# A change to a kernel

A Trainium2 kernel in Tile for eight cores. Each change is traced through the code before it is run; then its result is given, and at the end why.

## The inputs

From the reference program:

~~~python
kernel_name = 'mk_adj_preln_d1_adj_512_30dd0a'
_drawn_inputs = setup_float32
def setup_float32(seed: int = 0):
    np.random.seed(seed)
    _w = jnp.asarray
    def _rec_inputs():
        import jax
        import jax.numpy as jnp
        _gk = jax.random.key(0)
        x = -0.0002928 + 1 * jax.random.normal(jax.random.fold_in(_gk, 1), (16, 1024, 512), jnp.float32)
        _a = jax.random.bernoulli(jax.random.fold_in(_gk, 2), 0.03125, (1024, 1024))
        _af = _a.astype(jnp.float32)
        adj = _af
        return x, adj
    x, adj = _rec_inputs()
    def _L0_gnn_setup():
        import jax, jax.numpy as jnp
        import numpy as np
        B, N, D, H = (4, 2048, 512, 8)
        HD = D // H
        key = jax.random.key(0)
        ks = jax.random.split(key, 10)
        x = jax.random.normal(ks[0], (B, N, D), dtype=jnp.float32)
        adj = (jax.random.uniform(ks[1], (N, N)) < 0.1).astype(jnp.float32)
        s = 1.0 / np.sqrt(D)
        Wq = jax.random.normal(ks[2], (D, D), dtype=jnp.float32) * s
        Wk = jax.random.normal(ks[3], (D, D), dtype=jnp.float32) * s
        Wv = jax.random.normal(ks[4], (D, D), dtype=jnp.float32) * s
        Wo = jax.random.normal(ks[5], (D, D), dtype=jnp.float32) * s
        bq = jnp.zeros((D,), jnp.float32)
        bk = jnp.zeros((D,), jnp.float32)
        bv = jnp.zeros((D,), jnp.float32)
        bo = jnp.zeros((D,), jnp.float32)
        return {'x': x, 'adj': adj, 'Wq': Wq, 'bq': bq, 'Wk': Wk, 'bk': bk, 'Wv': Wv, 'bv': bv, 'Wo': Wo, 'bo': bo}
    _L0_gnn_all = _L0_gnn_setup()
    _L0_gnn_in = {k: v for k, v in _L0_gnn_all.items() if k in ('Wq', 'bq', 'Wk', 'bk', 'Wv', 'bv', 'Wo', 'bo', )}
    del _L0_gnn_all
    return {
        "x": x,
        "adj": adj,
        "L0_gnn_Wq": _L0_gnn_in["Wq"],
        "L0_gnn_bq": _L0_gnn_in["bq"],
        "L0_gnn_Wk": _L0_gnn_in["Wk"],
        "L0_gnn_bk": _L0_gnn_in["bk"],
        "L0_gnn_Wv": _L0_gnn_in["Wv"],
        "L0_gnn_bv": _L0_gnn_in["bv"],
        "L0_gnn_Wo": _L0_gnn_in["Wo"],
        "L0_gnn_bo": _L0_gnn_in["bo"],
    }
def setup_float32(seed=0):
    import zlib
    import numpy as np
    out = dict(_drawn_inputs(seed))
    spreads = {'L0_gnn_bq': (0.0, 0.8),
     'L0_gnn_bk': (0.0, 0.8),
     'L0_gnn_bv': (0.0, 0.1),
     'L0_gnn_bo': (0.0, 0.1)}
    factors = {}
    for name, (base, spread) in spreads.items():
        noise = np.random.default_rng([zlib.crc32(name.encode()), seed]).standard_normal(out[name].shape)
        drawn = base * np.exp(spread * noise) if base else spread * noise
        out[name] = jnp.asarray(drawn.astype(out[name].dtype))
    for name, factor in factors.items():
        out[name] = (out[name] * factor).astype(out[name].dtype)
    return out
def setup_inputs():
    return {k: jnp.asarray(v).astype(jnp.bfloat16) for k, v in setup_float32(0).items()}
~~~

## The kernel

This version passes the check below.

~~~python
from contextlib import ExitStack
from concourse import bass, mybir
from concourse.libnrt import PhysicalAddress, get_dma_mask_from_physical, logical_to_physical_core_id
from concourse.masks import make_identity
AF = mybir.ActivationFunctionType
ALU = mybir.AluOpType
F32 = mybir.dt.float32
BF = mybir.dt.bfloat16
ET = mybir.EngineType
P = 128
H = 8
D = 512
N = 1024
GROUP = [list(range(8))]
def input_shard_spec():
    return {}
SAFE = 8 * 70.0
TINY = 1e-36
class Filler:
    def __init__(self, name, cost, release, deadline, fn, after=()):
        self.name, self.cost, self.release, self.deadline, self.fn, self.after = name, cost, release, deadline, fn, after
        self.slot = None
        self.lead = 2 if name[0] == "t" else 1
def place(fill, ng, load):
    left = list(fill)
    credit = 0
    def ready(f):
        return not any(f in o.after for o in left)
    for g in range(ng - 1, -1, -1):
        credit = min(credit, load) + load
        while True:
            forced = [f for f in left if f.release >= g and f.deadline >= g and ready(f)]
            cand = [f for f in left if f.deadline >= g and ready(f)]
            if forced:
                c = max(forced, key=lambda f: (f.deadline >= 10 ** 5, f.deadline, fill.index(f)))
            elif cand and credit > 0:
                c = max(cand, key=lambda f: (f.release, fill.index(f)))
            else:
                break
            c.slot = g if c.release <= g else c.release
            left.remove(c)
            credit -= c.cost if c.slot == g else 0
            for p in c.after:
                p.deadline = min(p.deadline, c.slot - (c.slot < ng) * p.lead)
    for f in left:
        f.slot = -1
def exact_softmax_path(tc, ins, out, bad):
    nc = tc.nc
    x, adj = ins["x"], ins["adj"]
    with tc.If(bad != 0):
        with tc.sbuf_pool(name="fc", bufs=1) as fc, tc.sbuf_pool(name="fw", bufs=2) as fw, \
                tc.psum_pool(name="fs", bufs=2) as fs, tc.psum_pool(name="fm", bufs=2) as fm:
            idn = fc.tile([P, P], BF, name="f_idn")
            make_identity(nc, idn[:])
            mhalf = fc.tile([P, 1], F32, name="f_mhalf")
            nc.gpsimd.memset(mhalf[:], -0.5)
            W = {}
            bias = {}
            for n in "qkvo":
                W[n] = fc.tile([P, 4, D], BF, name=f"f_W{n}")
                nc.sync.dma_start(out=W[n][:], in_=ins[f"L0_gnn_W{n}"][:, :].rearrange("(c p) d -> p c d", p=P))
                bias[n] = fc.tile([P, D], BF, name=f"f_b{n}")
                nc.sync.dma_start(out=bias[n][:], in_=ins[f"L0_gnn_b{n}"][:].partition_broadcast(P))
            neg = fc.tile([P, 8, N], F32, name="f_neg")
            for i in range(8):
                ab = fw.tile([P, N], BF, name="f_ab", tag="f_p")
                nc.sync.dma_start(out=ab[:], in_=adj[i * P:(i + 1) * P, :])
                nc.vector.tensor_scalar(neg[:, i, :], ab[:], -1.0, 1.0, ALU.mult, ALU.add)
                nc.vector.tensor_scalar(neg[:, i, :], neg[:, i, :], -1e9, None, ALU.mult)
            xt = fc.tile([P, 8, D], BF, name="f_xt")
            hT = fc.tile([P, 4, N], BF, name="f_hT")
            qT = fc.tile([P, 4, N], BF, name="f_qT")
            kT = fc.tile([P, 4, N], BF, name="f_kT")
            V = fc.tile([P, 8, D], BF, name="f_V")
            def flip(dst, src, n):
                w = fm.tile([P, 1024], BF, name="f_w", tag="f_w")
                for c in range(n):
                    nc.tensor.transpose(w[:, c * P:(c + 1) * P], src[:, c * P:(c + 1) * P], idn[:])
                nc.scalar.copy(dst, w[:, 0:n * P].rearrange("p (c k) -> p c k", c=n))
            def linear(n, i):
                w = fm.tile([P, D], F32, name="f_w", tag="f_w")
                for c in range(4):
                    nc.tensor.matmul(w[:], hT[:, c, i * P:(i + 1) * P], W[n][:, c, :], start=(c == 0), stop=(c == 3))
                return w
            with tc.For_i(0, 16, 1) as bi:
                nc.sync.dma_start(out=xt[:], in_=x[bass.ds(bi, 1), :, :].rearrange("o (t p) d -> p (o t) d", p=P))
                for i in range(8):
                    st = fw.tile([P, 6], F32, name="f_st")
                    mv = fw.tile([P, 2], F32, name="f_mv")
                    hn = fw.tile([P, D], BF, name="f_hn")
                    nc.vector.bn_stats(st[:], xt[:, i, :])
                    nc.vector.bn_aggr(mv[:], st[:])
                    nc.vector.tensor_scalar(mv[:, 1:2], mv[:, 1:2], 1e-5, None, ALU.add)
                    nc.gpsimd.tensor_tensor(mv[:, 1:2], mv[:, 1:2], mhalf[:], ALU.pow)
                    nc.vector.tensor_scalar(hn[:], xt[:, i, :], mv[:, 0:1], mv[:, 1:2], ALU.subtract, ALU.mult)
                    nc.vector.tensor_scalar(hn[:], hn[:], 0.0, None, ALU.max)
                    flip(hT[:, :, i * P:(i + 1) * P], hn, 4)
                for i in range(8):
                    for n, dst in (("q", qT), ("k", kT)):
                        r = fw.tile([P, D], BF, name="f_r", tag="f_hn")
                        nc.vector.tensor_tensor(r[:], linear(n, i)[:], bias[n][:], ALU.add)
                        flip(dst[:, :, i * P:(i + 1) * P], r, 4)
                    nc.vector.tensor_tensor(V[:, i, :], linear("v", i)[:], bias["v"][:], ALU.add)
                for i in range(8):
                    at = fw.tile([P, D], BF, name="f_at")
                    for h in range(H):
                        rows, c = slice(64 * (h % 2), 64 * (h % 2) + 64), h // 2
                        s = fs.tile([P, N], F32, name="f_s")
                        for j in range(2):
                            nc.tensor.matmul(s[:, j * 512:j * 512 + 512], qT[rows, c, i * P:(i + 1) * P],
                                             kT[rows, c, j * 512:j * 512 + 512], start=True, stop=True)
                        sc = fw.tile([P, N], F32, name="f_sc")
                        nc.vector.scalar_tensor_tensor(sc[:], s[:], 0.125, neg[:, i, :], ALU.mult, ALU.add)
                        nm = fw.tile([P, 1], F32, name="f_nm")
                        nc.vector.tensor_reduce(nm[:], sc[:], mybir.AxisListType.X, ALU.max)
                        nc.vector.tensor_scalar(sc[:], sc[:], nm[:], None, ALU.subtract)
                        z = fw.tile([P, 1], F32, name="f_z")
                        p = fw.tile([P, N], BF, name="f_p", tag="f_p")
                        nc.scalar.activation(p[:], sc[:], AF.Exp, accum_out=z[:])
                        pT = fw.tile([P, 8, P], BF, name="f_pT")
                        flip(pT[:], p, 8)
                        o = fm.tile([P, 64], F32, name="f_o", tag="f_w")
                        for j in range(8):
                            nc.tensor.matmul(o[:], pT[:, j, :], V[:, j, h * 64:h * 64 + 64],
                                             start=(j == 0), stop=(j == 7))
                        nc.vector.reciprocal(z[:], z[:])
                        nc.vector.tensor_scalar(at[:, h * 64:h * 64 + 64], o[:], z[:], None, ALU.mult)
                    aT = fw.tile([P, 4, P], BF, name="f_aT")
                    flip(aT[:], at, 4)
                    w = fm.tile([P, D], F32, name="f_w", tag="f_w")
                    for c in range(4):
                        nc.tensor.matmul(w[:], aT[:, c, :], W["o"][:, c, :], start=(c == 0), stop=(c == 3))
                    xb = fw.tile([P, D], F32, name="f_xb")
                    nc.gpsimd.tensor_tensor(xb[:], xt[:, i, :], bias["o"][:], ALU.add)
                    r = fw.tile([P, D], BF, name="f_res")
                    nc.vector.tensor_tensor(r[:], w[:], xb[:], ALU.add)
                    nc.sync.dma_start(out=out[bass.ds(bi, 1), i * P:(i + 1) * P, :].rearrange("o p d -> p (o d)"), in_=r[:])
def kernel(tc, ins, outs):
    nc = tc.nc
    x, adj, out = ins["x"], ins["adj"], outs[0]
    units = [(0, 0, 512), (0, 512, 512), (1, 0, 512), (1, 512, 256), (1, 768, 256)]
    NE = 16
    ND = 12
    WARM = 80
    with ExitStack() as es0:
        flg = es0.enter_context(tc.sbuf_pool(name="flg", bufs=1))
        badi = flg.tile([1, 1], mybir.dt.int32, name="badi")
        fast_path(tc, ins, out, units, NE, ND, WARM, badi)
        bad = nc.values_load(badi[0:1, 0:1], min_val=0, max_val=P)
        exact_softmax_path(tc, ins, out, bad)
def fast_path(tc, ins, out, units, NE, ND, WARM, badi):
    nc = tc.nc
    x, adj = ins["x"], ins["adj"]
    with ExitStack() as es:
        cst = es.enter_context(tc.sbuf_pool(name="cst", bufs=1))
        big = es.enter_context(tc.sbuf_pool(name="big", bufs=1))
        ptp = es.enter_context(tc.sbuf_pool(name="ptp", bufs=10))
        drp = es.enter_context(tc.tile_pool(name="drp", bufs=1, space=bass.MemoryType.DRAM))
        wk = es.enter_context(tc.sbuf_pool(name="wk", bufs=4))
        sps = es.enter_context(tc.psum_pool(name="sps", bufs=3))
        wps = es.enter_context(tc.psum_pool(name="wps", bufs=2))
        pid = nc.sync.partition_id()
        idn = cst.tile([P, P], BF, name="idn")
        make_identity(nc, idn[:])
        mhalf = cst.tile([P, 1], F32, name="mhalf")
        nc.gpsimd.memset(mhalf[:], -0.5)
        land = drp.tile([ND, 8, P, D], BF, name="land")
        xt = [big.tile([P, 8, D], BF, name=f"xt{b}", tag=f"xt{b}") for b in range(2)]
        hn = {}
        hT = [big.tile([P, 4, N], BF, name=f"hT{b}", tag=f"hT{b}") for b in range(2)]
        qT = [big.tile([P, 4, N], BF, name=f"qT{b}", tag=f"qT{b}") for b in range(2)]
        kT = [big.tile([P, 4, N], BF, name=f"kT{b}", tag=f"kT{b}") for b in range(2)]
        va = [big.tile([P, 8, H, 65], BF, name=f"va{b}") for b in range(2)]
        adjT = big.tile([P, 8, N], BF, name="adjT")
        W = {n: cst.tile([P, 4, D], BF, name=f"W{n}") for n in "qkvo"}
        bqk = cst.tile([12, P], BF, name="bqk")
        bqkT = cst.tile([P, 12], F32, name="bqkT")
        bvb = cst.tile([P, 4, P], BF, name="bvb")
        cvec = cst.tile([P, D], F32, name="cvec")
        bo = cst.tile([P, D], BF, name="bo")
        def wsrc(n):
            return ins[f"L0_gnn_W{n}"][:, :].rearrange("(c p) d -> p c d", p=P)
        ones = cst.tile([P, 1], BF, name="ones")
        onesm = cst.tile([P, P], BF, name="onesm")
        sel = cst.tile([P, 2], F32, name="sel")
        gates = cst.tile([P, 18], F32, name="gates")
        ak = [cst.tile([P, 4], F32, name=f"ak{b}") for b in range(2)]
        aq0 = cst.tile([P, 2], F32, name="aq0")
        gsc = cst.tile([P, 2], F32, name="gsc")
        ok = cst.tile([P, 4], F32, name="ok")
        nc.gpsimd.memset(onesm[:], 1.0)
        nc.gpsimd.memset(sel[:], 0.0)
        nc.gpsimd.memset(sel[0:64, 0:1], 1.0)
        nc.gpsimd.memset(sel[64:128, 1:2], 1.0)
        nc.gpsimd.memset(gates[:], 1.0)
        okall = cst.tile([P, 8], F32, name="okall")
        land_ok = cst.tile([P, 8], F32, name="land_ok")
        nc.gpsimd.memset(ones[:], 1.0)
        nc.gpsimd.memset(okall[:], 1.0)
        nc.gpsimd.memset(land_ok[:], 1.0)
        myadj = wk.tile([P, N], BF, name="myadj", bufs=1)
        def xsrc(b):
            return x[bass.ds(pid * 2 + b, 1), :, :].rearrange("o n d -> (o n) d")
        nc.scalar.dma_start(out=bqk[0:4, :], in_=ins["L0_gnn_bq"][:].rearrange("(c p) -> c p", p=P))
        nc.scalar.dma_start(out=bqk[4:8, :], in_=ins["L0_gnn_bk"][:].rearrange("(c p) -> c p", p=P))
        nc.scalar.dma_start(out=bqk[8:12, :], in_=ins["L0_gnn_bv"][:].rearrange("(c p) -> c p", p=P))
        xs0 = xsrc(0)
        for i in range(4):
            if i == 2:
                nc.sync.dma_start(out=W["k"][:], in_=wsrc("k"))
                nc.sync.dma_start(out=W["q"][:], in_=wsrc("q"))
            nc.sync.dma_start(out=xt[0][:, 2 * i:2 * i + 2, :],
                              in_=xs0[256 * i:256 * i + 256, :].rearrange("(t p) d -> p t d", p=P))
        nc.sync.dma_start_transpose(out=adjT[:, :, 0:512], in_=adj[0:512, :])
        nc.sync.dma_start(out=W["v"][:], in_=wsrc("v"))
        nc.sync.dma_start(out=bo[:], in_=ins["L0_gnn_bo"][:].partition_broadcast(P))
        nc.sync.dma_start(out=xt[1][:], in_=xsrc(1).rearrange("(t p) d -> p t d", p=P))
        nc.sync.dma_start_transpose(out=adjT[:, :, 512:1024], in_=adj[512:1024, :])
        nc.sync.dma_start(out=W["o"][:], in_=wsrc("o"))
        nc.sync.dma_start(out=myadj[:], in_=adj[bass.ds(pid * P, P), :])
        for b in range(2):
            nc.gpsimd.memset(va[b][:, :, :, 64:65], 1.0)
        rstd = {}
        def ln_stats(b, i2):
            mv = wk.tile([P, 2, 2], F32, name="mv", tag="mv")
            rs = wk.tile([P, 2, 1], F32, name="rs", tag="rs")
            for t in range(2):
                st = wk.tile([P, 6], F32, name="st", tag="st")
                nc.vector.bn_stats(st[:], xt[b][:, 2 * i2 + t, :])
                nc.vector.bn_aggr(mv[:, t, :], st[:])
            nc.vector.tensor_scalar(rs[:], mv[:, :, 1:2], 1e-5, None, ALU.add)
            nc.gpsimd.tensor_tensor(rs[:], rs[:], mhalf[:].unsqueeze(1).to_broadcast([P, 2, 1]), ALU.pow)
            rstd[b, i2] = mv, rs
        def ln_norm(b, i2):
            mv, rs = rstd[b, i2]
            for t in range(2):
                i = 2 * i2 + t
                hn[b, i] = wk.tile([P, D], BF, name="hn", tag="hn", bufs=4)
                nc.vector.tensor_scalar(hn[b, i][:], xt[b][:, i, :], mv[:, t, 0:1], rs[:, t, :],
                                        ALU.subtract, ALU.mult)
        def ln_norm1(i2):
            ln_norm(1, i2)
            for i in (2 * i2, 2 * i2 + 1):
                nc.vector.tensor_scalar(hn[1, i][:], hn[1, i][:], 0.0, None, ALU.max)
                nc.sync.dma_start_transpose(out=hT[1][:, :, i * P:(i + 1) * P], in_=hn[1, i][:])
        def wtile(dt=F32):
            return wps.tile([P, 512 if dt == F32 else 1024], dt, name="w", tag="w")
        def transpose_h(b, i2):
            w = wtile(BF)
            wv = w[:].rearrange("p (t c k) -> p t c k", t=2, c=4)
            for t in range(2):
                for c in range(4):
                    nc.tensor.transpose(wv[:, t, c, :], hn[b, 2 * i2 + t][:, c * P:(c + 1) * P], idn[:])
            o = hT[b][:, :, 256 * i2:256 * i2 + 256].rearrange("p c (t k) -> p t c k", t=2)
            if i2 < 2:
                nc.scalar.activation(o, wv, AF.Relu)
            else:
                nc.vector.tensor_scalar(o, wv, 0.0, None, ALU.max)
        def proj_qk(b, which, c, half):
            dst = qT if which == "q" else kT
            w = wtile()
            for kc in range(4):
                nc.tensor.matmul(w[:], W[which][:, kc, c * P:(c + 1) * P], hT[b][:, kc, half * 512:half * 512 + 512],
                                 start=(kc == 0), stop=(kc == 3))
            o = dst[b][:, c, half * 512:half * 512 + 512]
            if which == "q":
                nc.scalar.activation(o, w[:], AF.Identity, bias=bqkT[:, c:c + 1])
            else:
                nc.scalar.copy(o, w[:])
            return w
        AX = mybir.AxisListType.X
        prods = {}
        def amax(dst, src):
            nc.vector.tensor_reduce(dst, src, AX, ALU.max, apply_absolute_value=True)
        def bound_a(b, pr, half):
            if half == 0:
                amax(ak[b][:, pr:pr + 1], kT[b][:, pr, :])
            aq = wk.tile([P, 1], F32, name="aq", tag="aq")
            amax(aq[:], qT[b][:, pr, half * 512:half * 512 + 512])
            prod(b, pr, aq[:], (b, pr, half))
        def prod(b, pr, aq, key):
            prods[key] = wk.tile([P, 2], BF, name="prod", tag="prod")
            nc.vector.tensor_scalar(prods[key][:], sel[:], ak[b][:, pr:pr + 1], aq, ALU.mult, ALU.mult)
        def gate(key, idx):
            w = wtile()
            nc.tensor.matmul(w[:, 0:2], onesm[:], prods[key][:], start=True, stop=True)
            g2 = wk.tile([P, 2], F32, name="g2", tag="g2")
            nc.vector.tensor_scalar(g2[:], w[:, 0:2], SAFE, None, ALU.is_le, ALU.min, accum_out=gates[:, idx:idx + 1])
        def bound_b(b, pr, half):
            idx = 8 * b + 2 * pr + half
            gate((b, pr, half), idx)
            q = qT[b][:, pr, half * 512:half * 512 + 512]
            nc.vector.tensor_scalar(q, q, gates[:, idx:idx + 1], None, ALU.mult)
        def first_bound(wk_ps, wq_ps):
            amax(ak[0][:, 0:1], wk_ps[:])
            amax(aq0[:, 0:1], wq_ps[:])
            amax(aq0[:, 1:2], bqkT[:, 0:1])
            nc.vector.tensor_tensor(aq0[:, 0:1], aq0[:, 0:1], aq0[:, 1:2], ALU.add)
            prod(0, 0, aq0[:, 0:1], "s0")
            gate("s0", 16)
            nc.vector.tensor_scalar(gsc[:, 0:1], gates[:, 16:17], 0.125, None, ALU.mult)
        def second_bound():
            amax(aq0[:, 1:2], kT[0][:, 0, 512:1024])
            nc.vector.tensor_tensor(ak[0][:, 0:1], ak[0][:, 0:1], aq0[:, 1:2], ALU.max)
            prod(0, 0, aq0[:, 0:1], "s1")
        def second_gate():
            gate("s1", 0)
            nc.vector.tensor_scalar(gsc[:, 1:2], gates[:, 0:1], 0.125, None, ALU.mult)
        def proj_v(b, i):
            w = wtile()
            for kc in range(4):
                nc.tensor.matmul(w[:], hT[b][:, kc, i * P:(i + 1) * P], W["v"][:, kc, :],
                                 start=(kc == 0), stop=(kc == 3))
            nc.scalar.copy(va[b][:, i, :, 0:64], w[:].rearrange("p (h e) -> p h e", h=H))
        pts = {}
        masks = []
        def mask():
            if masks:
                eng, pt, m = masks.pop(0)
                eng.tensor_tensor(pt[:], pt[:], m, ALU.mult)
        attn = {}
        mine = {}
        def s_batch(u, pr, j):
            b, q0, qb = units[u]
            nk = 512 // qb
            for t in range(2):
                s = sps.tile([P, 2, nk, qb], F32, name="s", tag="s")
                pt = ptp.tile([P, 2, nk, qb], BF, name="pt", tag="pt", bufs=20)
                kt0 = (2 * j + t) * nk
                for kk in range(nk):
                    for h in range(2):
                        r = slice(64 * h, 64 * h + 64)
                        nc.tensor.matmul(s[:, h, kk, :], kT[b][r, pr, (kt0 + kk) * P:(kt0 + kk + 1) * P],
                                         qT[b][r, pr, q0:q0 + qb], start=True, stop=True)
                sc = gsc[:, j // 2:j // 2 + 1] if (u, pr) == (0, 0) else 0.125
                nc.scalar.activation(pt[:], s[:], AF.Exp, scale=sc)
                m = adjT[:, kt0:kt0 + nk, q0:q0 + qb].unsqueeze(1).to_broadcast([P, 2, nk, qb])
                eng = nc.gpsimd if j < 2 and t == 0 and (u, pr) != (0, 0) else nc.vector
                masks.append((eng, pt, m))
                pts[u, pr, 2 * j + t] = pt
        def av(u, pr, h):
            b, q0, qb = units[u]
            nk = 512 // qb
            nq = qb // P
            if u not in attn:
                attn[u] = wk.tile([P, nq, D], BF, name="attn", tag="attn", bufs=3)
            w = wtile()
            wv = w[:, 0:nq * 65].rearrange("p (q e) -> p q e", e=65)
            hd = 2 * pr + h
            for qt in range(nq):
                for kt in range(8):
                    pt = pts[u, pr, kt // nk]
                    nc.tensor.matmul(wv[:, qt, :], pt[:, h, kt % nk, qt * P:(qt + 1) * P], va[b][:, kt, hd, :],
                                     start=(kt == 0), stop=(kt == 7))
            rz = wk.tile([P, 4, 1], F32, name="rz", tag="rz")
            nc.vector.tensor_scalar(rz[:, 0:nq, :], wv[:, :, 64:65], TINY, None, ALU.max)
            nc.vector.reciprocal(rz[:, 0:nq, :], rz[:, 0:nq, :])
            nc.vector.tensor_tensor(attn[u][:, :, hd * 64:hd * 64 + 64], wv[:, :, 0:64],
                                    rz[:, 0:nq, :].to_broadcast([P, nq, 64]), ALU.mult)
        def out_bias():
            nc.gpsimd.tensor_copy(bvb[:], bqkT[:, 8:12].unsqueeze(2).to_broadcast([P, 4, P]))
            w = wtile()
            for c in range(4):
                nc.tensor.matmul(w[:], bvb[:, c, :], W["o"][:, c, :], start=(c == 0), stop=(c == 3))
            nc.vector.tensor_tensor(cvec[:], w[:], bo[:], ALU.add)
        def trans_o(u, qt):
            aT = wk.tile([P, 4, P], BF, name="aT", tag="aT", bufs=3)
            w = wtile(BF)
            wv = w[:, 0:512].rearrange("p (c k) -> p c k", c=4)
            for c in range(4):
                nc.tensor.transpose(wv[:, c, :], attn[u][:, qt, c * P:(c + 1) * P], idn[:])
            if u == len(units) - 1:
                nc.scalar.copy(aT[:], wv)
            else:
                nc.vector.tensor_copy(aT[:], wv)
            aTs[u, qt] = aT
        aTs = {}
        def proj_o(u, qt, e):
            b, q0, qb = units[u]
            ti = q0 // P + qt
            mn = big.tile([P, D], BF, name=f"mine{e}")
            xb = wk.tile([P, D], F32, name="xb", tag="xb", bufs=2)
            nc.gpsimd.tensor_tensor(xb[:], xt[b][:, ti, :], cvec[:], ALU.add)
            w = wtile()
            for c in range(4):
                nc.tensor.matmul(w[:], aTs[u, qt][:, c, :], W["o"][:, c, :], start=(c == 0), stop=(c == 3))
            nc.vector.tensor_tensor(mn[:], w[:], xb[:], ALU.add)
            ob = out.rearrange("(r b) (t p) d -> b t r p d", b=2, p=P)[b, ti]
            for arm in tc.SwitchCoreId([ET.Pool, ET.SP], n=256):
                rank = arm.logical % 8
                base = arm.logical - rank
                dst = logical_to_physical_core_id(base, arm.node_id_4)
                sem = cc.sems[e % ND]
                if rank == 0:
                    if e == 0:
                        cc.wait_entry_barrier(synchronizes=[land[:]])
                    if e == ND:
                        cc.wait_entry_barrier(synchronizes=[t[:] for t in land2] + [land_ok[:]])
                    nc.sync.dma_start(out=ob[0], in_=mn[:])
                    tot = 0
                    for r in range(1, 8):
                        src = logical_to_physical_core_id(base + r, arm.node_id_4)
                        tot += bin(get_dma_mask_from_physical(src, arm.pa.phys)).count("1")
                    if e < ND:
                        cc.wait_inc(sem, tot, acquire=[land[e]])
                        nc.sync.dma_start(out=ob[1:8], in_=land[e, 1:8])
                    else:
                        cc.wait_inc(sem, tot, acquire=[land2[e - ND][:]])
                        nc.sync.dma_start(out=ob[1:8].rearrange("r p d -> p r d"), in_=land2[e - ND][:, 1:8])
                else:
                    pa = PhysicalAddress.from_phys(dst, node_id=arm.node_id_4)
                    to = land[e, rank] if e < ND else land2[e - ND][:, rank, :]
                    cc.remote_dma(to, mn[:], remote_sem=sem, pid=pa.pnc, routing_id=pa.rid,
                                  dma_engine_mask=get_dma_mask_from_physical(arm.pa.phys, dst))
            sent.append(e)
        sent = []
        def check_adj():
            sq = wk.tile([P, N], BF, name="sq", bufs=1)
            nc.gpsimd.tensor_tensor(sq[:], myadj[:], myadj[:], ALU.mult)
            return sq
        def send_ok():
            nc.vector.tensor_reduce(ok[:, 3:4], gates[:], AX, ALU.min)
            nc.vector.tensor_reduce(ok[:, 0:1], ok[:, 1:4], AX, ALU.min)
            for arm in tc.SwitchCoreId([ET.Pool], n=256):
                rank = arm.logical % 8
                base = arm.logical - rank
                dst = logical_to_physical_core_id(base, arm.node_id_4)
                sem = cc.sems[NE - ND]
                if rank == 0:
                    tot = 0
                    for r in range(1, 8):
                        src = logical_to_physical_core_id(base + r, arm.node_id_4)
                        tot += bin(get_dma_mask_from_physical(src, arm.pa.phys)).count("1")
                    cc.wait_inc(sem, tot, acquire=[land_ok[:]])
                    nc.gpsimd.tensor_copy(okall[:, 1:8], land_ok[:, 1:8])
                    nc.gpsimd.tensor_copy(okall[:, 0:1], ok[:, 0:1])
                else:
                    pa = PhysicalAddress.from_phys(dst, node_id=arm.node_id_4)
                    cc.remote_dma(land_ok[:, rank:rank + 1], ok[:, 0:1], remote_sem=sem, pid=pa.pnc, routing_id=pa.rid,
                                  dma_engine_mask=get_dma_mask_from_physical(arm.pa.phys, dst))
        def count_bad():
            mn = wk.tile([P, 1], F32, name="mnok", bufs=1)
            bd = wk.tile([P, 1], BF, name="bd", bufs=1)
            nc.vector.tensor_reduce(mn[:], okall[:], mybir.AxisListType.X, ALU.min)
            nc.vector.tensor_scalar(bd[:], mn[:], 0.5, None, ALU.is_lt)
            w = wtile()
            nc.tensor.matmul(w[0:1, 0:1], bd[:], ones[:], start=True, stop=True)
            nc.vector.tensor_copy(badi[:], w[0:1, 0:1])
        gaps = [(u, pr, j) for u in range(len(units)) for pr in range(4) for j in range(4 if units[u][2] == 512 else 2)]
        first = {}
        last = {}
        for i, (u, pr, j) in enumerate(gaps):
            first.setdefault((u, pr), i)
            last[u, pr] = i
        ng = len(gaps)
        fill = []
        SL = 263
        FAR = 10 ** 6
        def add(name, cost, rel, dl, fn, after=()):
            f = Filler(name, cost, rel, dl, fn, after)
            fill.append(f)
            return f
        unit0 = {0: 0, 1: 2}
        vf = {}
        for b in range(2):
            fu = unit0[b]
            rel = 0 if b == 0 else first[fu - 1, 0] - 4
            for pr in range(4):
                g = first[fu, pr]
                kf = {}
                for half in range(2):
                    if (b, pr, half) != (0, 0, 0):
                        kf[half] = add(f"k{b}{pr}{half}", 4 * SL, rel, max(g - 4 + 4 * half, 0) if (b, pr) == (0, 0) else g - 4, lambda b=b, pr=pr, half=half: proj_qk(b, "k", pr, half))
                if (b, pr) != (0, 0):
                    kf[2] = add(f"q{b}{pr}0", 4 * SL, rel, g - 4, lambda b=b, pr=pr: proj_qk(b, "q", pr, 0))
                if (b, pr) == (0, 0):
                    add("A000", 0, 1, 1, second_bound)
                    add("B000", 60, 1, 1, second_gate)
                else:
                    a = add(f"A{b}{pr}0", 0, rel, g - 3, lambda b=b, pr=pr: bound_a(b, pr, 0), list(kf.values()))
                    add(f"B{b}{pr}0", 60, rel, g - 2, lambda b=b, pr=pr: bound_b(b, pr, 0), [a])
                g = first[fu + 1, pr]
                kf = add(f"q{b}{pr}1", 4 * SL, rel, g - 4, lambda b=b, pr=pr: proj_qk(b, "q", pr, 1))
                a = add(f"A{b}{pr}1", 0, rel, g - 3, lambda b=b, pr=pr: bound_a(b, pr, 1), [kf])
                add(f"B{b}{pr}1", 60, rel, g - 2, lambda b=b, pr=pr: bound_b(b, pr, 1), [a])
            vf[b] = [add(f"v{b}{i}", 4 * SL, rel + i // 4, FAR, lambda b=b, i=i: proj_v(b, i)) for i in range(8)]
        add("bias", 4 * SL, 12, 14, out_bias)
        avs = {}
        e = 0
        for u, (b, q0, qb) in enumerate(units):
            nq = qb // P
            for pr in range(4):
                for h in range(2):
                    avs[u, pr, h] = add(f"av{u}{pr}{h}", nq * 8 * 33, last[u, pr] + 2, last[u, pr] + 4,
                                        lambda u=u, pr=pr, h=h: av(u, pr, h), vf[b])
            for qt in range(nq):
                t = add(f"t{u}{qt}", 4 * 66, last[u, 3] + 3, FAR, lambda u=u, qt=qt: trans_o(u, qt),
                        [avs[u, pr, h] for pr in range(4) for h in range(2)])
                step = 3 if u < 2 else 2
                tail = u == len(units) - 1
                rl = last[u, 3] + 4 + step * qt * (not tail)
                add(f"o{u}{qt}", 4 * SL, rl, FAR if tail else rl + step - 1, lambda u=u, qt=qt, e=e: proj_o(u, qt, e), [t])
                e += 1
        order = [f for f in fill if f.release >= ng]
        for f in order:
            if f.name[0] == "o":
                fill.remove(f)
                fill.append(f)
        load = sum(f.cost for f in fill if f.release < ng) / ng
        place(fill, ng, load)
        slots = {}
        for f in fill:
            slots.setdefault(min(f.slot, ng), []).append(f)
        with tc.manual_schedule(engines={ET.PE, ET.Activation, ET.DVE}), ExitStack() as es2:
            def warm(n):
                t = sps.tile([P, 2, 1, 512], F32, name="s", tag="s")
                for i in range(n):
                    nc.tensor.matmul(t[:, i % 2, 0, 0:P], idn[:], idn[:], start=True, stop=True)
            warm(56)
            w = wtile(BF)
            nc.tensor.transpose(w[:, 0:12], bqk[:], idn[0:12, 0:12])
            nc.scalar.copy(bqkT[:], w[:, 0:12])
            ln_stats(0, 0)
            ln_stats(0, 1)
            ln_norm(0, 0)
            transpose_h(0, 0)
            warm(8)
            ln_norm(0, 1)
            transpose_h(0, 1)
            warm(8)
            ln_stats(0, 2)
            ln_stats(0, 3)
            w0 = proj_qk(0, "k", 0, 0)
            w1 = proj_qk(0, "q", 0, 0)
            ln_norm(0, 2)
            ln_norm(0, 3)
            first_bound(w0, w1)
            transpose_h(0, 2)
            transpose_h(0, 3)
            pre = {2 * i2 + 3: [lambda i2=i2: ln_stats(1, i2)] for i2 in range(4)}
            pre.update({2 * i2 + 4: [lambda i2=i2: ln_norm1(i2)] for i2 in range(4)})
            cc = None
            land2 = []
            checked = []
            for f in slots.get(-1, []):
                f.fn()
            for i, (u, pr, j) in enumerate(gaps):
                if len(sent) == ND and not land2:
                    es2.pop_all().close()
                    land2 += [big.tile([P, 8, D], BF, name=f"land2{t}", tag=f"{t}0") for t in ("xt", "hT", "qT", "kT")]
                    cc = es2.enter_context(tc.collective(replica_groups=GROUP, shared_outs=[t[:] for t in land2] + [land_ok[:]], sems=NE - ND + 1, alternate_barrier_sems=True))
                if i == 14:
                    cc = es2.enter_context(tc.collective(replica_groups=GROUP, shared_outs=[land[:]], sems=ND, alternate_barrier_sems=True))
                if i == 16:
                    sq = check_adj()
                if i == 24:
                    nc.vector.tensor_tensor(sq[:], sq[:], myadj[:], ALU.is_equal)
                    nc.vector.tensor_reduce(ok[:, 1:2], sq[:], AX, ALU.min)
                    nc.vector.tensor_reduce(ok[:, 2:3], myadj[:], AX, ALU.max)
                if len(sent) > ND and i > 59 and not checked:
                    checked.append(i)
                    send_ok()
                late = len(masks)
                s_batch(u, pr, j)
                todo = [f.fn for f in slots.get(i, [])]
                for fn in pre.get(i, []):
                    fn()
                if i == ng - 1:
                    late = len(masks)
                while late or todo:
                    while late and (i == ng - 1):
                        mask()
                        late -= 1
                    if late:
                        mask()
                        late -= 1
                    if todo:
                        todo.pop(0)()
            while masks:
                mask()
            for f in slots.get(ng, []):
                f.fn()
            count_bad()
~~~

## The check

Each version is built for the chip and then run in the instruction-level simulator with its race detector on. The run must end, and the outputs must be finite and agree with the reference within bounds. A version can fail by a data race, a semaphore race, a deadlock, NaN or inf, wrong values, a read of memory that it has not written, or a refusal by the build. The simulator fills memory that was never written with NaN and refuses most reads of bytes that still belong to an earlier tile. Tile gives a tile its slot at its first write; tiles of one tag take their slots in the order in which the code first writes them, while other ready work may be reordered; a deadlock over slots is found when the kernel is built.

## Change 1, to the kernel above

~~~diff
--- before.py
+++ after.py
@@ -20,7 +20,7 @@
     def __init__(self, name, cost, release, deadline, fn, after=()):
         self.name, self.cost, self.release, self.deadline, self.fn, self.after = name, cost, release, deadline, fn, after
         self.slot = None
-        self.lead = 2 if name[0] == "t" else 1
+        self.lead = 2 if name[0] in "tA" else 1
 def place(fill, ng, load):
     left = list(fill)
     credit = 0
@@ -320,22 +320,28 @@
                 eng.tensor_tensor(pt[:], pt[:], m, ALU.mult)
         attn = {}
         mine = {}
-        def s_batch(u, pr, j):
+        def s_batch(u, pr, j, mid=None):
             b, q0, qb = units[u]
             nk = 512 // qb
+            ss = []
             for t in range(2):
                 s = sps.tile([P, 2, nk, qb], F32, name="s", tag="s")
-                pt = ptp.tile([P, 2, nk, qb], BF, name="pt", tag="pt", bufs=20)
+                ss.append(s)
                 kt0 = (2 * j + t) * nk
                 for kk in range(nk):
                     for h in range(2):
                         r = slice(64 * h, 64 * h + 64)
                         nc.tensor.matmul(s[:, h, kk, :], kT[b][r, pr, (kt0 + kk) * P:(kt0 + kk + 1) * P],
                                          qT[b][r, pr, q0:q0 + qb], start=True, stop=True)
+            if mid:
+                mid()
+            for t in range(2):
+                pt = ptp.tile([P, 2, nk, qb], BF, name="pt", tag="pt", bufs=20)
+                kt0 = (2 * j + t) * nk
                 sc = gsc[:, j // 2:j // 2 + 1] if (u, pr) == (0, 0) else 0.125
-                nc.scalar.activation(pt[:], s[:], AF.Exp, scale=sc)
+                nc.scalar.activation(pt[:], ss[t][:], AF.Exp, scale=sc)
                 m = adjT[:, kt0:kt0 + nk, q0:q0 + qb].unsqueeze(1).to_broadcast([P, 2, nk, qb])
-                eng = nc.gpsimd if j < 2 and t == 0 and (u, pr) != (0, 0) else nc.vector
+                eng = nc.gpsimd if j == 0 and t == 0 and (u, pr) != (0, 0) and u < len(units) - 1 else nc.vector
                 masks.append((eng, pt, m))
                 pts[u, pr, 2 * j + t] = pt
         def av(u, pr, h):
@@ -374,13 +380,16 @@
             else:
                 nc.vector.tensor_copy(aT[:], wv)
             aTs[u, qt] = aT
+            b, q0, qb = units[u]
+            xbs[u, qt] = wk.tile([P, D], F32, name="xb", tag="xb", bufs=4)
+            nc.gpsimd.tensor_tensor(xbs[u, qt][:], xt[b][:, q0 // P + qt, :], cvec[:], ALU.add)
         aTs = {}
+        xbs = {}
         def proj_o(u, qt, e):
             b, q0, qb = units[u]
             ti = q0 // P + qt
             mn = big.tile([P, D], BF, name=f"mine{e}")
-            xb = wk.tile([P, D], F32, name="xb", tag="xb", bufs=2)
-            nc.gpsimd.tensor_tensor(xb[:], xt[b][:, ti, :], cvec[:], ALU.add)
+            xb = xbs[u, qt]
             w = wtile()
             for c in range(4):
                 nc.tensor.matmul(w[:], aTs[u, qt][:, c, :], W["o"][:, c, :], start=(c == 0), stop=(c == 3))
@@ -470,18 +479,17 @@
                 kf = {}
                 for half in range(2):
                     if (b, pr, half) != (0, 0, 0):
-                        kf[half] = add(f"k{b}{pr}{half}", 4 * SL, rel, max(g - 4 + 4 * half, 0) if (b, pr) == (0, 0) else g - 4, lambda b=b, pr=pr, half=half: proj_qk(b, "k", pr, half))
+                        kf[half] = add(f"k{b}{pr}{half}", 4 * SL, rel, max(g - 4 + 4 * half, 0) if (b, pr) == (0, 0) else max(g - 6, 0), lambda b=b, pr=pr, half=half: proj_qk(b, "k", pr, half))
                 if (b, pr) != (0, 0):
-                    kf[2] = add(f"q{b}{pr}0", 4 * SL, rel, g - 4, lambda b=b, pr=pr: proj_qk(b, "q", pr, 0))
+                    kf[2] = add(f"q{b}{pr}0", 4 * SL, rel, max(g - 6, 0), lambda b=b, pr=pr: proj_qk(b, "q", pr, 0))
                 if (b, pr) == (0, 0):
                     add("A000", 0, 1, 1, second_bound)
-                    add("B000", 60, 1, 1, second_gate)
                 else:
-                    a = add(f"A{b}{pr}0", 0, rel, g - 3, lambda b=b, pr=pr: bound_a(b, pr, 0), list(kf.values()))
+                    a = add(f"A{b}{pr}0", 0, rel, g - 4 + (g == 4), lambda b=b, pr=pr: bound_a(b, pr, 0), list(kf.values()))
                     add(f"B{b}{pr}0", 60, rel, g - 2, lambda b=b, pr=pr: bound_b(b, pr, 0), [a])
                 g = first[fu + 1, pr]
-                kf = add(f"q{b}{pr}1", 4 * SL, rel, g - 4, lambda b=b, pr=pr: proj_qk(b, "q", pr, 1))
-                a = add(f"A{b}{pr}1", 0, rel, g - 3, lambda b=b, pr=pr: bound_a(b, pr, 1), [kf])
+                kf = add(f"q{b}{pr}1", 4 * SL, rel, g - 6, lambda b=b, pr=pr: proj_qk(b, "q", pr, 1))
+                a = add(f"A{b}{pr}1", 0, rel, g - 4, lambda b=b, pr=pr: bound_a(b, pr, 1), [kf])
                 add(f"B{b}{pr}1", 60, rel, g - 2, lambda b=b, pr=pr: bound_b(b, pr, 1), [a])
             vf[b] = [add(f"v{b}{i}", 4 * SL, rel + i // 4, FAR, lambda b=b, i=i: proj_v(b, i)) for i in range(8)]
         add("bias", 4 * SL, 12, 14, out_bias)
@@ -534,7 +542,7 @@
             w1 = proj_qk(0, "q", 0, 0)
             ln_norm(0, 2)
             ln_norm(0, 3)
-            first_bound(w0, w1)
+            mids = {0: lambda: first_bound(w0, w1), 2: second_gate}
             transpose_h(0, 2)
             transpose_h(0, 3)
             pre = {2 * i2 + 3: [lambda i2=i2: ln_stats(1, i2)] for i2 in range(4)}
@@ -561,7 +569,7 @@
                     checked.append(i)
                     send_ok()
                 late = len(masks)
-                s_batch(u, pr, j)
+                s_batch(u, pr, j, mids.get(i))
                 todo = [f.fn for f in slots.get(i, [])]
                 for fn in pre.get(i, []):
                     fn()
~~~

### Trace

1. The hunks, in order.
 - `Filler.lead`: 2 also for names beginning with "A"; scheduling slots only.
 - `s_batch`: both `s` tiles (tag "s", 3 slots) are filled first, then `mid()` runs, then the two `pt` tiles, exps and masks; fewer masks go to gpsimd.
 - `trans_o`/`proj_o`: the `xb` write moves to `trans_o`; tag "xb" goes from 2 to 4 bufs.
 - Fillers: earlier deadlines for k, q and A; `B000` removed.
 - `first_bound(w0, w1)` is removed from its place before `transpose_h(0, 2)` and becomes the mid of gap 0; `second_gate` becomes the mid of gap 2.
 - The loop passes `mids.get(i)`.

2. `xb`. The tile `xbs[u, qt]` is written in `trans_o` by `nc.gpsimd.tensor_tensor(xbs[u, qt][:], xt[b]..., cvec[:], ALU.add)`, with SBUF operands only, so it is legal for GpSimd. Each `proj_o` has its own t filler in `after`, so the write precedes the read under the same key. At most three aT tiles can be outstanding (`bufs=3`), and four xb slots cover that. For u=0, `cvec` comes from `out_bias`, with deadline 14; unit 0's last gap is 15 and its t filler releases at 18. The write is in time.

3. Space: two more xb slots add 4096 bytes per partition, so a sum is due.
 - cst: W 16384, cvec 2048, bo 1024, bvb 1024, idn and onesm 512, small tiles about 736; together 21728.
 - big: xt, hT, qT and kT are eight tiles of 8192 = 65536; va 16640; adjT 16384; mine 16 x 1024 = 16384; together 114944. The land2 tiles reuse tags.
 - ptp: 20 x 2048 = 40960.
 - wk: hn 4096, attn 12288, aT 3072, xb 8192, sq and myadj 4096, small tiles about 960; together 32704.
 - With `badi` the total is about 210368 bytes. The Trainium skill's SBUF page gives about 208 KiB usable, or 212992. It fits with about 2.6 KB left.

4. `s_batch`. Two "s" tiles are written before either is read by an exp. With 3 slots of 2 banks each, gap i's first tile may take the free third slot, and its second waits for the exp of gap i-1's t=0 tile, which stands earlier on the Activation queue. No exp of gap i is needed by either tile. PSUM holds 3 x 2 + 2 x 1 = 8 banks, as before. Closed.

5. `second_gate` as the mid of gap 2. It needs `prods["s1"]`, written by `second_bound` (A000: release 1, deadline 1, so slot 1). That in turn reads `kT[0][:, 0, 512:1024]`, from k001 with deadline 0. Gap 2 is the first use of `gsc[:, 1:2]` (`j // 2` = 1), and `mid()` precedes its exps. Written before read.

6. `first_bound` as the mid of gap 0. Its product, `gsc[:, 0:1]`, is read by gap 0's exps, which come after `mid()`. The value side is therefore in order. `ak[0][:, 0:1]` is also set there, before `second_bound` in gap 1.

7. The inputs of `first_bound` are another matter: `amax(ak[0][:, 0:1], wk_ps[:])` and `amax(aq0[:, 0:1], wq_ps[:])` read the PSUM tiles `w0` and `w1` themselves. Both come from `wps.tile(..., tag="w")` in a pool with `bufs=2`. How many "w" tiles are first written between `w0` and these reads? Listed in written order:
 - bias transpose: slot A
 - `transpose_h(0, 0)`: B
 - `transpose_h(0, 1)`: A
 - `w0 = proj_qk(0, "k", 0, 0)`: B
 - `w1 = proj_qk(0, "q", 0, 0)`: A
 - `transpose_h(0, 2)`: needs w0's slot
 - `transpose_h(0, 3)`: needs w1's slot
 - any fillers in slot -1
 - gap 0: `s_batch`, whose `mid()` reads w0 and w1.
 
 Before the change the reads stood ahead of `transpose_h(0, 2)`, so the slots came free in time. Now `transpose_h(0, 2)` asks for a third live "w" tile while w0 and w1 each still have a reader to come.

8. Could the two slots be freed by something else, or the reads be moved forward? A tile is released after all its accessors, and the DVE amax is one of w0's accessors alongside the Activation copy. The section runs under `tc.manual_schedule(engines={ET.PE, ET.Activation, ET.DVE})`, so PE and DVE follow the written order. On the DVE queue, `transpose_h(0, 2)` takes the `else` branch (`i2 < 2` is false): `nc.vector.tensor_scalar(o, wv, 0.0, None, ALU.max)`. It stands before `amax(..., wk_ps[:])`. The Trainium skill's TensorE page also makes the VectorE queue strict FIFO, so the amax cannot pass it at run time.

9. The ring, link by link:
 - PE: the transposes of `transpose_h(0, 2)` wait for w0's slot.
 - w0's slot waits for DVE `amax(ak[0][:, 0:1], w0)`.
 - That amax sits behind the DVE `tensor_scalar` of `transpose_h(0, 2)`.
 - That `tensor_scalar` reads `wv`, the output of the blocked transposes.
 
 The ring needs no timing: it holds on every schedule that keeps written order. On PE the gap 0 score matmuls also stand behind the transposes. Does the spare "s" slot help? No, "w" and "s" are different pools.

10. Could the tile instead be overwritten, making w0's read stale? Slot reuse in Tile waits for release rather than overwriting, and the slot is taken at the first write, so the request finds no free slot and waits. That outcome is a deadlock over slots, not a stale read.

11. Remaining places, briefly. Moving masks between gpsimd and vector touches SBUF tiles only. The `lead` and deadline edits move slots; their effect on every placement was not computed, but any such fault would come after the block before gap 0.

12. Forecast: the one certain fault is the slot cycle on tag "w", from postponing the readers of w0 and w1 past two new allocations in a two-slot pool. It precedes any numerical result and should be found while the kernel is being built.

Verdict before the run: it deadlocks (chance of passing: 3 in 100).

### Result

The version deadlocked.

~~~text
concourse.bass_interp.DeadlockException: Deadlock detected!
Tile w_354 (needed by I-355, InstMatmult from kernel.py::253) is waiting for a slot of tag 'w' (without tag= or offset=, a tile's tag is its name) of pool 'wps' (bufs=2); all of that tag's slots are held by w_334, w_340.
If the tiles on a line above must be live at the same time, raise bufs= for their tag or give some of them another tag.
Core 0, ins I-356, InstMatmult from kernel.py::253 deadlocked waiting for instruction I-355, InstMatmult from kernel.py::253 to start in instruction I-356
Core 0, ins I-357, InstMatmult from kernel.py::253 deadlocked waiting for instruction I-356, InstMatmult from kernel.py::253 to start in instruction I-357
Core 0, ins I-359, InstMatmult from kernel.py::253 deadlocked waiting for instruction I-358, InstMatmult from kernels/tile_own_6
~~~

## Trying a fix

Steps 7 to 10 found this. `w_334` and `w_340` are `w0` and `w1`, whose amax readers were postponed to gap 0's mid; `w_354` is the tile of `transpose_h(0, 2)`, and `I-355` its first transpose. The readers must return ahead of it; the gate can stay postponed.

~~~diff
--- before.py
+++ after.py
@@ -280,5 +280,5 @@
             prod(b, pr, aq[:], (b, pr, half))
         def prod(b, pr, aq, key):
-            prods[key] = wk.tile([P, 2], BF, name="prod", tag="prod")
+            prods[key] = wk.tile([P, 2], BF, name="prod", tag="prod", bufs=10)
             nc.vector.tensor_scalar(prods[key][:], sel[:], ak[b][:, pr:pr + 1], aq, ALU.mult, ALU.mult)
         def gate(key, idx):
@@ -298,4 +298,5 @@
             nc.vector.tensor_tensor(aq0[:, 0:1], aq0[:, 0:1], aq0[:, 1:2], ALU.add)
             prod(0, 0, aq0[:, 0:1], "s0")
+        def first_gate():
             gate("s0", 16)
             nc.vector.tensor_scalar(gsc[:, 0:1], gates[:, 16:17], 0.125, None, ALU.mult)
@@ -543,5 +544,6 @@
             ln_norm(0, 2)
             ln_norm(0, 3)
-            mids = {0: lambda: first_bound(w0, w1), 2: second_gate}
+            first_bound(w0, w1)
+            mids = {0: first_gate, 2: second_gate}
             transpose_h(0, 2)
             transpose_h(0, 3)
~~~

The DVE reads of `w0` and `w1` now precede `transpose_h(0, 2)`, so both slots can come free. The new risk is `prods["s0"]`, live across the slot -1 fillers, where early A fillers write more of its tag. Ten buffers cover `s0`, `s1` and the seven other products of batch 0, for at most 192 bytes of the 2.6 KB left. The changed filler placement was not fully computed and is the main remaining doubt. Chance of passing: 77 in 100.

The patched version passed the check.

The pass confirms that returning `first_bound(w0, w1)` ahead of `transpose_h(0, 2)` removes the slot cycle; the patch cures the fault for the check, and the patched version was not run on a chip. It gives up only the late place of the DVE reads and of the `s0` product, while the gate stays in gap 0. The need for `bufs=10` on "prod" is not proven.

## Why change 1 failed

The code's rule decides this: `wps` has `bufs=2`, and a "w" tile keeps its slot until its last reader, while `manual_schedule` fixes the order of PE, Activation and DVE. Before the change `first_bound(w0, w1)` stood ahead of `transpose_h(0, 2)` and `transpose_h(0, 3)`, so the last readers of `w0` and `w1` waited for neither. With `first_gate` split off, only the gate, with its own later "w", remains in gap 0.

On a chip. The build stops while the instructions are being ordered, so no program exists and nothing reaches a chip.

The trace in hindsight. The forecast of a deadlock was right. Steps 7 to 9 decided it, and they hold. Step 10's choice of waiting over overwriting is confirmed by the message. The space sum recounts to 210368 bytes, roughly 2.5 KB below the usable space of about 208 KiB; the patched version takes at most 192 bytes of these for "prod". Step 11 left the `lead` and deadline placements uncomputed, and step 2 did not compute the placement of the t and o fillers. The patched version keeps those edits and the four "xb" slots, so its pass settles both for the check, though with ten "prod" buffers in place.

To carry over. When a reader of a rotating tile is moved later under a manual schedule, count the tiles of that tag first written between its producer and the new place, and check whether the reader queues behind an instruction that needs one of them.
